# A change to a kernel

A Trainium2 kernel in raw Bass. Each change is traced through the code before it is run; then its result is given, and at the end why.

## The inputs

From the reference program:

~~~python
kernel_name = 'mk_flamingo_gated_d2_seqx_r8_606c4e'
~~~

The reference program's inputs, by name, type and shape:

~~~text
x: float32 [128, 64, 128]
ctx_1024: float32 [128, 64, 128]
mask_1x1xSxS2_ff0: float32 [1, 1, 64, 64]
mask_BxS2_bk1: bool [128, 64]
g_xattn: float32 [2]
g_ffn: float32 [2]
L0_xattn_Wq: float32 [128, 128]
L0_xattn_bq: float32 [128]
L0_xattn_Wk: float32 [128, 128]
L0_xattn_bk: float32 [128]
L0_xattn_Wv: float32 [128, 128]
L0_xattn_bv: float32 [128]
L0_xattn_Wo: float32 [128, 128]
L0_xattn_bo: float32 [128]
L0_ffn_router_w: float32 [8, 128]
L0_ffn_w_fc: float32 [8, 128, 512]
L0_ffn_b_fc: float32 [8, 512]
L0_ffn_w_proj: float32 [8, 512, 128]
L0_ffn_b_proj: float32 [8, 128]
L1_xattn_Wq: float32 [128, 128]
L1_xattn_bq: float32 [128]
L1_xattn_Wk: float32 [128, 128]
L1_xattn_bk: float32 [128]
L1_xattn_Wv: float32 [128, 128]
L1_xattn_bv: float32 [128]
L1_ffn_W1: float32 [512, 128]
L1_ffn_b1: float32 [512]
L1_ffn_W2: float32 [128, 512]
L1_ffn_b2: float32 [128]
~~~

## The kernel

This version passes the check below. Parts that the changes do not touch are left out, as marked.

~~~python
from contextlib import ExitStack
import concourse.bass as bass
from concourse import mybir
ALU = mybir.AluOpType
ACT = mybir.ActivationFunctionType
AX_X = mybir.AxisListType.X
F32 = mybir.dt.float32
F32R = mybir.dt.float32r
BF16 = mybir.dt.bfloat16
U8 = mybir.dt.uint8
U32 = mybir.dt.uint32
P = 128
BATCH, SEQ, DM = 128, 64, 128
NTOK = BATCH * SEQ
TILES = NTOK // P
QUAD = 4
SUPERS = TILES // QUAD
ST = QUAD * P
HEADS, DH = 16, 8
# ... lines 20 to 25 left out
RT = ST
EXPERTS = 8
REGION = NTOK + RT
ETILES = (2 * NTOK + EXPERTS * (RT - 1)) // RT
RW = DM + 4
SPARE = ETILES - 2 * NTOK // RT
PADDED = EXPERTS + SPARE
MAGIC = 12582912.0
HID = 512
CHUNKS = HID // P
CT = 2 * QUAD
# ... lines 37 to 42 stand in the diff
def layer0(nc, ctx, d, g, sb, sem):
    x_sb, stats, ident, tg = g["x_sb"], g["stats"], g["ident"], g["tanh_gates"]
    mean, rstd = g["mean"], g["rstd"]
    tokens_to, weights_to, ball, tables, ends = (g[n] for n in ("tokens_to", "weights_to", "ball", "tables", "ends"))
    wq, wk, wv, wo, bv, bo = (sb(f"a_{n}", [P, DM], F32) for n in ("wq", "wk", "wv", "wo", "bv", "bo"))
    bq, bk = (sb(f"a_{n}", [P, 1], F32) for n in ("bq", "bk"))
    mask = sb("a_mask", [P, SEQ], F32)
    ctx_in = sb("a_ctx_in", [P, CTX_RING, QUAD, DM], F32)
    diff1, var1, nmr = (sb(f"a_{n}", [P, TILES], F32) for n in ("diff1", "var1", "nmr"))
    xn = sb("a_xn", [P, 2, QUAD, DM], F32)
    xn_t = sb("a_xn_t", [P, ST], F32)
    ctx_t = sb("a_ctx_t", [P, ST], F32)
    q_t = sb("a_q_t", [P, 2, ST], F32)
    spread = sb("a_spread", [P, 2, QUAD, ST], F32)
# ... lines 57 to 59 left out
    probs = sb("a_probs", [P, 4, HEADS, SEQ], F32)
    top = sb("a_top", [P, 4, HEADS], F32)
    probs_t = sb("a_probs_t", [P, 2, GROUPS, P], F32)
# ... lines 63 to 69 stand in the diff
    bias_rows = sb("r_bias_rows", [EXPERTS * (CHUNKS + 1), P], F32)
    raw = sb("r_raw", [P, 2, 2, HID], F32)
    parts = sb("r_parts", [P, 2, 4, HID], F32R)
# ... lines 73 to 75 left out
    rows = sb("r_rows", [P, RING, CT, 2, RW], F32)
    x2_t = sb("r_x2_t", [P, QUAD, P], F32)
    logits, work, order, earlier = (sb(f"r_{n}", TE, F32) for n in ("logits", "work", "order", "earlier"))
    hot = sb("r_hot", [P, 2, CT, EXPERTS], F32)
# ... lines 80 to 82 left out
    place = sb("r_place", [P, 2, TILES], U32)
    before, ones = (sb(f"r_{n}", [P, P], BF16) for n in ("before", "ones"))
    total, upto, resets = (sb(f"r_{n}", [P, EXPERTS, CT + 1], F32) for n in ("total", "upto", "resets"))
# ... lines 86 to 97 stand in the diff
    ps_o = ctx.enter_context(nc.psum_tensor("a_ps_o", [P, 512], F32))
    x_in = [sem(f"x_in{n}") for n in range(len(X_LOADS))]
# ... lines 100 to 115 stand in the diff
         "rw_in", "bias_in", "consts", "const_step", "resets_set", "mv_ready", "var2_ready", "rstd2_ready", "nmr2_ready", "row_ready",
         "x2t_ps", "x2t_sb", "l_ps", "l_sb", "small_ps", "small_sb", "hi_done", "lo_done", "weights_out", "first_pick",
         "second_pick", "ratio_ready", "cn_ps", "placed", "gate_set", "ids", "ends_ready", "table_step", "tables_ready",
         "padded"))
# ... lines 120 to 131 stand in the diff
    turn = ps_o[:, TURN_AT:TURN_AT + P]
    def band(i):
        return ps_s[:, i].rearrange("p t k q -> p (t k q)")
    def flat(bank):
        return bank[:].rearrange("p a b -> p (a b)")
    def exps_of(t):
# ... lines 138 to 151 stand in the diff
        def load_x(n):
            first, end = X_LOADS[n]
            sp.dma_start(x_sb[:, first:end, :], x_view[:, first:end, :]).then_inc(x_in[n], 16)
        def load_ctx(n):
            if n >= CTX_RING:
                sp.wait_ge(ct_ps, n - CTX_RING + 1)
            at = QUAD * (n % SUPERS)
# ... lines 159 to 168 stand in the diff
        sp.dma_start(bk[:], d["L0_xattn_bk"].rearrange("(p a) -> p a", a=1)).then_inc(k_in, 16)
        for n in range(1, FIRST // QUAD):
            load_x(n)
        sp.dma_start(wq[:], d["L0_xattn_Wq"]).then_inc(q_in, 16)
        sp.dma_start(bq[:], d["L0_xattn_bq"].rearrange("(p a) -> p a", a=1)).then_inc(q_in, 16)
        for n, name in enumerate(("g_xattn", "g_ffn")):
            sp.dma_start(tg[:, 2 * n:2 * n + 2], d[name].partition_broadcast(P)).then_inc(gates_in, 16)
        for dst, name in ((wv, "Wv"), (wo, "Wo")):
            sp.dma_start(dst[:], d["L0_xattn_" + name]).then_inc(w_in, 16)
        for dst, name in ((bv, "bv"), (bo, "bo")):
# ... lines 179 to 195 left out
        for s in range(0, SUPERS):
            load_ctx(s + CTX_RING)
            e = (s - 3) // 2
            if s % 2 and there(e, EXPERTS):
# ... lines 200 to 207 left out
                sp.dma_start(raw[:, e % 2, 0], d["L0_ffn_w_fc"][e]).then_inc(raw_in[e % 2], 16)
                sp.dma_start(raw[:, e % 2, 1].rearrange("p (a c) -> p a c", c=DM),
                             d["L0_ffn_w_proj"][e].rearrange("(a p) c -> p a c", p=P)).then_inc(raw_in[e % 2], 16)
# ... lines 211 to 217 stand in the diff
        sp.dma_start(weights_to[:, e], parts[:, e % 2].bitcast(F32)).then_inc(weights_out, 16)
        for v in range(SUPERS):
            if v + CTX_RING < SUPERS:
                load_ctx(SUPERS + v + CTX_RING)
# ... lines 222 to 236 stand in the diff
        pool.wait_ge(ident_step, 1)
        pool.affine_select(out=ident[:], in_=ident[:], compare_op=ALU.not_equal, fill=1.0, base=0,
                           pattern=[[-1, P]], channel_multiplier=1).then_inc(ident_step, 1)
        for u in range(2):
            pool.memset(vals[u][:], 0.0).then_inc(vals_set, 1)
        pool.wait_ge(vals_set, 2)
        for u in range(2):
            for r in range(2):
                column = vals[u][SEQ * r:SEQ * r + SEQ].rearrange("p t b (g w) -> p (t b g) w", w=2 * VW)
                pool.memset(column[:, :, VW * r + DH], 1.0).then_inc(ones_set, 1)
        pool.wait_ge(ones_set, 4)
        pool.wait_ge(w_in, 16 * 6)
# ... lines 249 to 268 stand in the diff
                          allow_small_or_imprecise_dtypes=True).then_inc(consts, 1)
                pool.iota(tnum[:], pattern=[[1, ETILES]], base=0, channel_multiplier=0,
                          allow_small_or_imprecise_dtypes=True).then_inc(consts, 1)
                pool.iota(base[:], pattern=[[REGION, EXPERTS]], base=0, channel_multiplier=0,
                          allow_small_or_imprecise_dtypes=True).then_inc(consts, 1)
                pool.iota(total[:, :, 0], pattern=[[REGION, EXPERTS]], base=0, channel_multiplier=0,
                          allow_small_or_imprecise_dtypes=True).then_inc(consts, 1)
            if nth == 3:
                every = rows[:].rearrange("p r t k w -> p (r t) k w")
                for k in range(2):
                    pool.iota(every[:, :, k, DM], pattern=[[2 * P, RING * CT]], base=k, channel_multiplier=2,
                              allow_small_or_imprecise_dtypes=True).then_inc(ids, 1)
                    pool.memset(every[:, :, k, DM + 2:RW], 0.0).then_inc(ids, 1)
        for s in STEPS:
            for j in range(QUAD):
                t = s * QUAD + j
                m = s - 2
                if there(t, TILES):
                    pool.wait_ge(top_ready, t + 1)
                    pool.tensor_tensor(probs[:, j], probs[:, j], top[:, j].unsqueeze(2).broadcast_to([P, HEADS, SEQ]),
                                       ALU.subtract).then_inc(shifted, 1)
                if there(m, SUPERS) and j == 0:
                    four = slice(QUAD * m, QUAD * m + QUAD)
                    pool.wait_ge(mv_ready, QUAD * m + QUAD)
                    if m == 0:
                        pool.wait_ge(consts, 2)
# ... lines 295 to 306 stand in the diff
                if j == 0 and s % 2 == 0 and RING <= c < NCH:
                    pool.wait_ge(sent[c % RING], rows_sent(c - RING))
                    pool.tensor_scalar(rows[:, c % RING, :, :, DM], rows[:, c % RING, :, :, DM],
                                       2.0 * P * CT * RING, 1.0, ALU.add, ALU.mult).then_inc(ids, 1)
                q = t - SCATTER_LAG
                if there(q, TILES):
                    c = q // CT
                    if q % CT == 0:
                        pool.wait_ge(row_ready, CT * c + CT)
                        pool.wait_ge(placed, PLACE_OPS * c + PLACE_OPS)
# ... lines 317 to 325 left out
    def _(act):
        def spread_keys(n, heads_of):
            for k in heads_of:
                act.activation(spread[:, n % 2, k], flat(ps_1), ACT.Identity,
                               bias=own_bk[:, k:k + 1], scale=own[:, k:k + 1]).then_inc(k_sb, 1)
# ... lines 331 to 338 left out
        def copy_context(n):
            act.wait_ge(ct_ps, n + 1)
            act.activation(ctx_t[:], flat(ps_1), ACT.Copy).then_inc(ct_sb, 1)
# ... lines 342 to 354 left out
        copy_context(0)
        normalise(0, range(QUAD))
        act.wait_ge(q_in, 32)
        act.activation(bq[:], bq[:], ACT.Copy, scale=DH ** -0.5).then_inc(bq_set, 1)
        act.wait_ge(own_set, 2)
        act.wait_ge(k_ps, 1)
# ... lines 361 to 366 left out
        act.wait_ge(gates_in, 32)
        act.activation(tg[:], tg[:], ACT.Tanh).then_inc(gates_ready, 1)
# ... lines 369 to 375 stand in the diff
                act.wait_ge(v1_ps, v - 1)
            else:
                act.wait_ge(v_ps, SUPERS)
# ... lines 379 to 395 stand in the diff
            for h in range(2):
                act.wait_ge(pt_ps, t * 2 - 3 + h)
                act.activation(probs_t[:, j % 2, 4 * h:4 * h + 4, :], ps_pt[h][:], ACT.Exp).then_inc(pt_sb, 1)
        def copy_heads(t):
            act.wait_ge(ot_ps, t - 2)
            act.activation(heads_t[:], turn, ACT.Copy).then_inc(ot_sb, 1)
        def token_rows(m, ks):
# ... lines 403 to 406 left out
            for k in ks:
                t2 = QUAD * m + k
                act.activation(rows[:, r, QUAD * (m % 2) + k, :, 0:DM],
                               x_sb[:, t2].unsqueeze(1).broadcast_to([P, 2, DM]), ACT.Identity,
                               bias=nmr2[:, t2:t2 + 1], scale=rstd2[:, t2:t2 + 1]).then_inc(row_ready, 1)
# ... lines 412 to 418 left out
        def copy_x2(m):
# ... lines 420 to 422 left out
            act.activation(x2_t[:], ps_pt[0][:], ACT.Copy).then_inc(x2t_sb, 1)
        def high_parts(e):
# ... lines 425 to 428 left out
            act.activation(hi, raw[:, e % 2], ACT.Copy).then_inc(hi_done, 1)
# ... lines 430 to 434 left out
        for s in STEPS:
            n, m = s + 1, s - 2
# ... lines 437 to 451 stand in the diff
                    high_parts(s // 2)
                if j == 0 and there(s + 2, SUPERS):
# ... lines 454 to 456 left out
                if j == 1 and there(n, SUPERS):
                    act.wait_ge(k_ps, n + 1)
# ... lines 459 to 461 left out
                if j == 2 and there(m, SUPERS):
                    token_rows(m, range(QUAD))
# ... lines 464 to 470 stand in the diff
                if t == TILES:
                    next_context(0)
                v = next_of(t)
                if v is not None:
                    if v == 0:
                        act.wait_ge(kv_in, 64)
                    if v + 1 < SUPERS:
# ... lines 478 to 486 stand in the diff
            for t in range(2):
                for i in range(BANDS):
                    for b in range(2):
                        at = slice(P * (j + t) + SEQ * b, P * (j + t) + SEQ * b + SEQ)
                        quarter = slice(32 * i, 32 * i + 32)
                        mm = pe.matmul(ps_s[SEQ * b:SEQ * b + SEQ, i, t], q_t[quarter, u, at], spread[quarter, u, :, at],
                                       start=True, stop=True)
            return mm
        def transpose_context(n):
            pe.wait_ge(loaded[n % CTX_RING], 16 * (n // CTX_RING) + 16)
            if n:
                pe.wait_ge(v_sb, n * 4)
            for k in range(QUAD):
                mm = pe.transpose(ps_1[:, k], ctx_in[:, n % CTX_RING, k, :], ident[:])
            mm.then_inc(ct_ps, 1)
# ... lines 502 to 506 left out
        def keys(n):
# ... lines 508 to 512 left out
        def values(n):
            pe.wait_ge(k_sb, n * 4 + 4)
            for k in range(QUAD):
                mm = pe.matmul(ps_1[:, k], ctx_t[:, P * k:P * k + P], wv[:], start=True, stop=True)
            mm.then_inc(v_ps, 1)
# ... lines 518 to 558 left out
        def router(m):
            pe.wait_ge(x2t_sb, m + 1)
            if m:
                pe.wait_ge(l_sb, m)
            for k in range(QUAD):
                at = LOGITS_AT + 32 * (m % 2) + EXPERTS * k
                mm = pe.matmul(ps_o[:, at:at + EXPERTS], x2_t[:, k], rw_t[:], start=True, stop=True)
            mm.then_inc(l_ps, 1)
        def counts(c):
            pe.wait_ge(second_pick, SECOND_OPS * c + SECOND_OPS)
            for at, sums in ((0, before), (1, ones)):
                mm = pe.matmul(ps_o[:, COUNTS_AT + 64 * at:COUNTS_AT + 64 * at + 64], sums[:],
                               chosen[:].rearrange("p t e -> p (t e)"), start=True, stop=True)
            mm.then_inc(cn_ps, 1)
        for s in STEPS:
            n, u, m = s + 1, s % 2, s - 2
            for j in range(QUAD):
                t = s * QUAD + j
                if there(t, TILES) and j % 2 == 0:
                    if j == 0:
                        pe.wait_ge(q_sb, s + 1)
                        pe.wait_ge(k_sb, s * 4 + 4)
                    if t >= 2:
                        pe.wait_ge(s_sb, t)
                    scores(j, u).then_inc(s_ps, 1)
                if t - 4 >= 0:
                    pe.wait_ge(o_sb, min(t - 3, TILES))
# ... lines 586 to 600 stand in the diff
                    for gr in range(GROUPS):
                        for b in range(2):
                            cols = slice(2 * VW * gr, 2 * VW * gr + 2 * VW)
                            mm = pe.matmul(ps_o[SEQ * b:SEQ * b + SEQ, cols],
# ... lines 605 to 611 stand in the diff
                    pe.wait_ge(shifted, t - 1)
                    if t - 2 >= 1:
                        pe.wait_ge(pt_sb, t * 2 - 4)
                    if (j == 1 or t == 2) and there(n, SUPERS):
                        pe.wait_ge(xt_sb, n + 1)
                    if j == 2 and s == 1:
                        pe.wait_ge(small_sb, 3)
                    if j == 3 and there(n, SUPERS):
                        pe.wait_ge(q_sb, n + 1)
                    if j == 0 and there(s - 3, SUPERS):
                        pe.wait_ge(x2t_sb, s - 2)
                    for h in range(2):
                        for k in range(4):
                            mm = pe.transpose(ps_pt[h][:, k, :],
# ... lines 626 to 637 stand in the diff
                    pe.wait_ge(o_sb, t - 2)
                    pe.transpose(turn, heads[:].rearrange("p h e -> p (h e)"), ident[:]).then_inc(ot_ps, 1)
                if j == 0 and there(n, SUPERS):
                    if t - 2 >= 0:
                        pe.wait_ge(pt_sb, t * 2 - 3)
# ... lines 643 to 654 stand in the diff
                if t == TILES:
                    next_context(0)
# ... lines 657 to 664 left out
    def _(dve):
        def row_stats(n):
            first, end = X_LOADS[n]
# ... lines 668 to 694 left out
        def first_choice(c):
            at = FIRST_OPS * c
            if c == 0:
                dve.wait_ge(consts, CONSTS)
            dve.wait_ge(l_sb, 2 * c + 2)
            dve.tensor_reduce(best[:, 0], logits[:], AX_X, ALU.max).then_inc(first_pick, 1)
            dve.wait_ge(first_pick, at + 1)
            dve.tensor_tensor(hot[:, 0], logits[:], wide(best[:, 0]), ALU.is_equal).then_inc(first_pick, 1)
            dve.wait_ge(first_pick, at + 2)
            dve.tensor_tensor(hot[:, 0], hot[:, 0], order[:], ALU.mult).then_inc(first_pick, 1)
            dve.wait_ge(first_pick, at + 3)
            dve.tensor_reduce(pick[:], hot[:, 0], AX_X, ALU.max).then_inc(first_pick, 1)
            dve.wait_ge(first_pick, at + 4)
            dve.tensor_tensor(hot[:, 0], order[:], wide(pick[:]), ALU.is_equal).then_inc(first_pick, 1)
        def second_choice(c):
            at = SECOND_OPS * c
            dve.wait_ge(first_pick, FIRST_OPS * c + FIRST_OPS)
            dve.scalar_tensor_tensor(out=work[:], in0=hot[:, 0], scalar=-FMAX, in1=logits[:], op0=ALU.mult, op1=ALU.add)\
                .then_inc(second_pick, 1)
            dve.wait_ge(second_pick, at + 1)
            dve.tensor_reduce(best[:, 1], work[:], AX_X, ALU.max).then_inc(second_pick, 1)
            dve.wait_ge(second_pick, at + 2)
            dve.tensor_tensor(hot[:, 1], work[:], wide(best[:, 1]), ALU.is_equal).then_inc(second_pick, 1)
            if c:
                dve.wait_ge(ratio_ready, c)
            dve.tensor_tensor(diff[:], best[:, 1], best[:, 0], ALU.subtract).then_inc(second_pick, 1)
            dve.wait_ge(second_pick, at + 3)
            dve.tensor_tensor(hot[:, 1], hot[:, 1], order[:], ALU.mult).then_inc(second_pick, 1)
            dve.wait_ge(second_pick, at + 5)
            dve.tensor_reduce(pick[:], hot[:, 1], AX_X, ALU.max).then_inc(second_pick, 1)
            dve.wait_ge(second_pick, at + 6)
            dve.tensor_tensor(hot[:, 1], order[:], wide(pick[:]), ALU.is_equal).then_inc(second_pick, 1)
            dve.wait_ge(second_pick, at + 7)
            if c:
                dve.wait_ge(cn_ps, c)
            dve.tensor_tensor(chosen[:], hot[:, 0], hot[:, 1], ALU.add).then_inc(second_pick, 1)
        def take_counts(c):
            counts = [ps_o[:, COUNTS_AT + 64 * a:COUNTS_AT + 64 * a + 64].rearrange("p (t e) -> p t e", e=EXPERTS)
# ... lines 733 to 751 left out
        def gates(c):
            at = GATE_OPS * c
            r = c % RING
            if c == 0:
                dve.wait_ge(gates_ready, 1)
            dve.wait_ge(ratio_ready, c + 1)
            dve.tensor_scalar(inv[:], ratio[:], 1.0, None, ALU.add).then_inc(gate_set, 1)
            dve.wait_ge(gate_set, at + 1)
            dve.reciprocal(inv[:], inv[:]).then_inc(gate_set, 1)
            dve.wait_ge(gate_set, at + 2)
            if c >= RING:
                dve.wait_ge(sent[r], rows_sent(c - RING))
            dve.tensor_scalar(rows[:, r, :, 0, DM + 1], inv[:], tg[:, 2:3], None, ALU.mult).then_inc(gate_set, 1)
            dve.wait_ge(gate_set, at + 3)
            dve.tensor_tensor(rows[:, r, :, 1, DM + 1], rows[:, r, :, 0, DM + 1], ratio[:], ALU.mult).then_inc(gate_set, 1)
# ... lines 767 to 778 left out
        def values(s):
            if s == 0:
                dve.wait_ge(ones_set, 4)
                dve.wait_ge(w_in, 16 * 6)
            dve.wait_ge(v_ps, s + 1)
            if s >= 2:
                dve.wait_ge(o_ps, (s - 1) * QUAD)
            for b in range(2):
                for r in range(2):
                    src = ps_1[SEQ * b:SEQ * b + SEQ].rearrange("p t (g r e) -> p t g r e", r=2, e=DH)
                    bias = bv[SEQ * b:SEQ * b + SEQ].rearrange("p (g r e) -> p g r e", r=2, e=DH)
                    out = vals[s % 2][SEQ * r:SEQ * r + SEQ, :, b].rearrange("p t (g w) -> p t g w", w=2 * VW)
                    dve.tensor_tensor(out[:, :, :, VW * r:VW * r + DH], src[:, :, :, r],
                                      bias[:, :, r].unsqueeze(1).broadcast_to([SEQ, QUAD, GROUPS, DH]),
                                      ALU.add).then_inc(v_sb, 1)
        def take_logits(m):
# ... lines 795 to 797 left out
            dve.tensor_copy(logits[:, QUAD * (m % 2):QUAD * (m % 2) + QUAD].rearrange("p t e -> p (t e)"),
                            ps_o[:, LOGITS_AT + 32 * (m % 2):LOGITS_AT + 32 * (m % 2) + 32]).then_inc(l_sb, 1)
        def row_offsets(m):
            four = slice(QUAD * m, QUAD * m + QUAD)
# ... lines 802 to 823 stand in the diff
                    if t >= 4:
                        dve.wait_ge(pt_ps, t * 2 - 6)
                    dve.tensor_tensor(probs[:, j].rearrange("p (i k) q -> p i k q", i=BANDS), ps_s[:, :, j % 2],
                                      mask[:].unsqueeze(1).unsqueeze(1).broadcast_to([P, BANDS, QUAD, SEQ]),
                                      ALU.subtract).then_inc(s_sb, 1)
                if there(t - 3, TILES):
                    dve.wait_ge(o_ps, t - 2)
                    if t - 3 >= 1:
# ... lines 832 to 873 stand in the diff
                if s == 0 and j == 1:
                    for n in range(FIRST // QUAD, len(X_LOADS)):
                        row_stats(n)
                    variances(slice(FIRST, TILES), 1)
                if s == 0 and j == 3:
                    scales(slice(FIRST, TILES), 1)
                    dve.wait_ge(resets_set, 1)
                    dve.memset(resets[:, :, 0], 0.0).then_inc(resets_set, 1)
                v = next_of(t)
                if v is not None:
# ... lines 884 to 918 stand in the diff
    with eng.Fori(0, (SUPERS - peeled - 2) // 2) as i:
        step(i * 2 + peeled, 0)
# ... lines 921 to 923 left out
def there(n, count):
    return not isinstance(n, int) or 0 <= n < count
def later(n, least):
    return not isinstance(n, int) or n >= least
def row(x, tile):
    return x[:, bass.ds(tile, 1), :].rearrange("p a c -> p (a c)")
BATCHES = ((0, 1), (1, 2), (2, 3), (3, 7), (7, 11), (11, 16))
SUMS_ON_DVE = 5
TWO_LOADS = ((0, 1), (1, 2), (2, 3), (3, 5), (5, 7), (7, 10), (10, 13), (13, 16))
def layer1_attention(nc, ctx, d, g, sb, sem):
    x_sb, ident, tg = g["x_sb"], g["ident"], g["tanh_gates"]
# ... lines 935 to 945 left out
    keys_t, vals = sb("c_keys_t", [P, 2, ST], F32), sb("c_vals", [P, 2, QUAD, DM], F32)
# ... lines 947 to 954 left out
    probs = sb("c_probs", [P, 2, QUAD, P], F32)
# ... lines 956 to 958 left out
    def bank(name):
        return ctx.enter_context(nc.psum_tensor(name, [P, QUAD, P], F32))
# ... lines 961 to 973 left out
     pt_ps, pt_sb, o_ps, gain_ready, x_out, stats_out, warmed) = (sem("c_" + n) for n in names)
# ... lines 975 to 983 left out
    def _(sp):
        def load_two(n):
            first, end = TWO_LOADS[n]
# ... lines 987 to 1185 left out
    def _(dve):
# ... lines 1187 to 1205 left out
        def step(s, batch=None):
# ... lines 1207 to 1218 left out
            if p >= 0:
                dve.wait_ge(gain_ready, p + 1)
                dve.wait_ge(o_ps, p + 1)
                for k in range(QUAD):
                    xs = x_sb[:, p * QUAD + k]
# ... lines 1224 to 1267 left out
def layer1_ffn(nc, ctx, d, g, sb, sem):
    x_sb, ident, tg = g["x_sb"], g["ident"], g["tanh_gates"]
# ... lines 1270 to 1290 left out
    scales = scale_buffers(sb, sem, "last")
    def qscale(dve, q, amax, namin, step, at):
        def then(ins, wait=True):
            nonlocal at
            at += 1
            ins.then_inc(step, 1)
            if wait:
                dve.wait_ge(step, at)
# ... lines 1299 to 1308 left out
    def bank(name):
        return ctx.enter_context(nc.psum_tensor(name, [P, CHUNKS, P], F32))
# ... lines 1311 to 1321 left out
     h_scale, x_less, b2_added, t_ready, c_ready, hq_ready, y_ps, x_out, stored, warmed) = (sem("d_" + n) for n in names)
# ... lines 1323 to 1338 left out
    def _(pool):
# ... lines 1340 to 1353 left out
        def add_bias(n):
            four = slice(n * QUAD, n * QUAD + QUAD)
            pool.tensor_tensor(x_sb[:, four, :], x_sb[:, four, :], b2[:].unsqueeze(1).broadcast_to([P, QUAD, DM]),
                               ALU.add).then_inc(b2_added, 1)
# ... lines 1358 to 1373 left out
    def _(act):
# ... lines 1375 to 1382 left out
        def evict_x(n):
# ... lines 1384 to 1386 left out
            act.activation(xqt[:, n % 2], ps_x[:].rearrange("p a b -> p (a b)"), ACT.Identity,
                           bias=qs[0][:, 9:10]).then_inc(xt_sb, 1)
# ... lines 1389 to 1392 left out
        for s in range(SUPERS):
            if s + 2 < SUPERS:
                round_x(s + 2)
            for c in range(CHUNKS):
                act.wait_ge(h_ps, s * 4 + c + 1)
                act.activation(hid[:, s, c, :], ps_h[c][:].rearrange("p a b -> p (a b)"), ACT.Gelu,
                               bias=b1[:, c:c + 1], scale=outscale[:, 0:1]).then_inc(h_sb, 1)
# ... lines 1400 to 1463 left out
        at = qscale(dve, qs[0], peaks[:, 0:1], peaks[:, 1:2], qstep, 0)
# ... lines 1465 to 1477 left out
        at = qscale(dve, qs[1], hps[:, 0:1], hps[:, 1:2], qstep, at)
# ... lines 1479 to 1504 left out
def experts(nc, ctx, d, g, sb, sem):
    ident = g["ident"]
    tokens_to, weights_to, ball, tables, results = (
        g[n] for n in ("tokens_to", "weights_to", "ball", "tables", "results"))
    NR = RT // P
    ROWS, SETS = 6, 3
    weights = sb("e_weights", [P, SETS, 4, HID], F32R)
    rows_in = sb("e_rows", [P, ROWS, NR, RW], F32)
    bias = sb("e_bias", [P, ROWS, CHUNKS + 1], F32)
# ... lines 1514 to 1518 left out
    to = sb("e_to", [P, 2, NR], U32)
# ... lines 1520 to 1524 left out
    (xt_ps, xt_hi, xt_lo, h_ps, h_sb, h_hi, h_lo, h_used, yt_sb, yr_ps, to_ready, y_sb) = (sem("e_" + n) for n in names)
# ... lines 1526 to 1528 left out
    with nc.Block() as block:
        @block.sync
        def _(sp):
            for n in range(ETILES):
# ... lines 1533 to 1537 left out
                first = sp.value_load(tables[0:1, 0, n:n + 1], min_val=0, max_val=EXPERTS * REGION + (SPARE - 1) * RT)
# ... lines 1539 to 1674 left out
    stats, mean, rstd = (g[n][:, tiles] for n in ("stats", "mean", "rstd"))
# ... lines 1676 to 1698 left out
def flamingo(nc, d, stages=None):
    with ExitStack() as whole:
        g = {
            "x_sb": whole.enter_context(nc.sbuf_tensor("x_sb", [P, TILES, DM], F32)),
            "stats": whole.enter_context(nc.sbuf_tensor("stats", [P, TILES, 6], F32)),
            "mean": whole.enter_context(nc.sbuf_tensor("mean", [P, TILES], F32)),
            "rstd": whole.enter_context(nc.sbuf_tensor("rstd", [P, TILES], F32)),
            "ext": whole.enter_context(nc.sbuf_tensor("ext", [P, 2, TILES], F32)),
            "wscale": whole.enter_context(nc.sbuf_tensor("wscale", [P, 2], F32)),
            "ident": whole.enter_context(nc.sbuf_tensor("ident", [P, P], F32)),
            "tanh_gates": whole.enter_context(nc.sbuf_tensor("tanh_gates", [P, 4], F32)),
            "ball": whole.enter_context(nc.sbuf_tensor("ball", [P, EXPERTS, CHUNKS + 1], F32)),
            "tables": whole.enter_context(nc.sbuf_tensor("tables", [1, 2, ETILES], U32)),
            "ends": whole.enter_context(nc.sbuf_tensor("ends", [1, EXPERTS], U32)),
# ... lines 1713 to 1719 left out
                def sb(name, shape, dt):
                    return shared.enter_context(nc.sbuf_tensor(name, shape, dt))
                def sem(name):
                    group_sems.append(nc.alloc_semaphore(name=name))
                    return group_sems[-1]
# ... lines 1725 to 1750 left out
~~~

## The check

Each version is built for the chip and then run in the instruction-level simulator with its race detector on. The run must end, and the outputs must be finite and agree with the reference within bounds. A version can fail by a data race, a semaphore race, a deadlock, NaN or inf, wrong values, a read of memory that it has not written, or a refusal by the build. The simulator fills memory that was never written with NaN and refuses most reads of bytes that still belong to an earlier tile.

## Change 1, to the kernel above

~~~diff
--- before.py
+++ after.py
@@ -37,6 +37,7 @@
 NCH = TILES // CT
 RING = 4
 CTX_RING = 4
+STAGED = 8
 FIRST = 3 * QUAD
 X_LOADS = [(t, t + QUAD) for t in range(0, FIRST, QUAD)] + [(t, t + 13) for t in range(FIRST, TILES, 13)]
 TURN_AT, LOGITS_AT, COUNTS_AT = 144, 272, 336
@@ -63,7 +64,7 @@
     rsum = sb("a_rsum", [P, HEADS], F32)
     heads = sb("a_heads", [P, HEADS, DH], F32)
     heads_t = sb("a_heads_t", [P, P], F32)
-    gated = sb("a_gated", [P, QUAD, DM], F32)
+    one = sb("a_one", [1, P], F32)
     TE = [P, CT, EXPERTS]
     rw = sb("r_rw", [EXPERTS, DM], F32)
     rw_t = sb("r_rw_t", [P, EXPERTS], F32)
@@ -86,12 +87,11 @@
     base, count, ntile, tile_end, skip = (sb(f"r_{n}", [P, EXPERTS], F32)
                                           for n in ("base", "count", "ntile", "tile_end", "skip"))
     tnum, trow, texp, past = (sb(f"r_{n}", [P, ETILES], F32) for n in ("tnum", "trow", "texp", "past"))
-    zeros = sb("r_zeros", [P, DM], F32)
-    pad = sb("r_pad", [P, PADDED, RT // P, RW - DM], F32)
+    pad = sb("r_pad", [P, RT // P, RW], F32)
     wk1, wv1, bv1 = (sb(f"n_{n}", [P, DM], F32) for n in ("wk1", "wv1", "bv1"))
     bk1 = sb("n_bk1", [P, 1], F32)
-    keys1 = sb("n_keys1", [P, 2, ST], F32)
-    values1 = sb("n_values1", [P, 2, QUAD, DM], F32)
+    keys1 = spread[:].rearrange("p u k t -> p (u k) t")
+    values1 = probs[:].rearrange("p j (h k) c -> p (j h) (k c)", h=2)
     ps_s = ctx.enter_context(nc.psum_tensor("a_ps_s", [P, BANDS, 2, QUAD, SEQ], F32))
     ps_pt = [ctx.enter_context(nc.psum_tensor(f"a_ps_pt{j}", [P, 4, P], F32)) for j in range(2)]
     ps_1 = ctx.enter_context(nc.psum_tensor("a_ps_1", [P, QUAD, P], F32))
@@ -100,16 +100,15 @@
     raw_in = [sem(f"r_raw_in{u}") for u in range(2)]
     sent = [sem(f"r_sent{r}") for r in range(RING)]
     loaded = [sem(f"a_loaded{b}") for b in range(CTX_RING)]
-    keys_out, values_out = ([sem(f"n_{n}_out{u}") for u in range(2)] for n in ("keys", "values"))
+    keys_out, values_out = ([sem(f"n_{n}_out{u}") for u in range(STAGED)] for n in ("keys", "values"))
     (gates_in, q_in, k_in, w_in, ident_step, gates_ready, bq_set, own_set, stats1, step1, var_ready, std_ready,
-     rstd_ready, nmr_ready, vals_set, ones_set, mask_set, bo_set, xn_ready, bo_added, xt_ps, ct_ps, xt_sb, ct_sb, q_ps,
+     rstd_ready, nmr_ready, vals_set, ones_set, mask_set, bo_set, xn_ready, xt_ps, ct_ps, xt_sb, ct_sb, q_ps,
      k_ps, q_sb, k_sb, v_ps, v_sb, s_ps, s_sb, top_ready, shifted, pt_ps, pt_sb, o_ps, rsum_ready, o_sb, ot_ps, ot_sb,
-     y_sb, x_out, stats2) = (sem("a_" + n) for n in (
+     y_sb, stats2) = (sem("a_" + n) for n in (
          "gates_in", "q_in", "k_in", "w_in", "ident_step", "gates_ready", "bq_set", "own_set", "stats1", "step1",
          "var_ready", "std_ready", "rstd_ready", "nmr_ready", "vals_set", "ones_set", "mask_set", "bo_set", "xn_ready",
-         "bo_added", "xt_ps", "ct_ps", "xt_sb", "ct_sb", "q_ps", "k_ps", "q_sb", "k_sb", "v_ps", "v_sb", "s_ps", "s_sb",
-         "top_ready", "shifted", "pt_ps", "pt_sb", "o_ps", "rsum_ready", "o_sb", "ot_ps", "ot_sb", "y_sb",
-         "x_out", "stats2"))
+         "xt_ps", "ct_ps", "xt_sb", "ct_sb", "q_ps", "k_ps", "q_sb", "k_sb", "v_ps", "v_sb", "s_ps", "s_sb",
+         "top_ready", "shifted", "pt_ps", "pt_sb", "o_ps", "rsum_ready", "o_sb", "ot_ps", "ot_sb", "y_sb", "stats2"))
     (rw_in, bias_in, consts, const_step, resets_set, mv_ready, var2_ready, rstd2_ready, nmr2_ready, row_ready, x2t_ps, x2t_sb, l_ps,
      l_sb, small_ps, small_sb, hi_done, lo_done, weights_out, first_pick, second_pick, ratio_ready, cn_ps, placed, gate_set,
      ids, ends_ready, table_step, tables_ready, padded) = (sem("r_" + n) for n in (
@@ -120,12 +119,13 @@
     (kv_in, k1_ps, k1_sb, v1_ps, v1_raw, v1_sb) = (sem("n_" + n) for n in (
         "kv_in", "k1_ps", "k1_sb", "v1_ps", "v1_raw", "v1_sb"))
     FIRST_OPS, SECOND_OPS, PLACE_OPS, GATE_OPS = 5, 8, 7, 4
-    CONSTS = 10
+    CONSTS = 9
     ctx_view = d["ctx_1024"].rearrange("(a b) s c -> (b s) a c", b=2)
     x_view = d["x"].rearrange("(a b) s c -> (b s) a c", b=2)
     STEPS = range(0, SUPERS + 6)
-    NEXT_SLOTS = (65, 66, 67, 69, 70, 71, 74, 75, 76, 78, 79, 80, 81, 82, 83, 84)
-    SCATTER_LAG = 23
+    NEXT_SLOTS = (65, 66, 67, 68, 69, 70, 71) + tuple(range(75, 84))
+    SCATTER_LAG = 20
+    PADS_AT, TABLES_AT = 8, 75
     def next_of(t):
         return NEXT_SLOTS.index(t) if t in NEXT_SLOTS else None
     context1 = (ctx_t, xn_t)
@@ -138,14 +138,11 @@
         return 2 * min(t + 1, TILES)
     def rows_sent(c):
         return 16 * 2 * CT * (c // RING + 1)
-    def padding(eng, n, first):
-        for columns, src in ((slice(0, DM), zeros[:].unsqueeze(1).broadcast_to([P, RT // P, DM])),
-                             (slice(DM, RW), pad[:, n])):
-            eng.dma_start(tokens_to[bass.ds(first, RT), columns].rearrange("(p r) w -> p r w", p=P), src)\
-                .then_inc(padded, 16)
+    def padding(eng, first):
+        eng.dma_start(tokens_to[bass.ds(first, RT), :].rearrange("(p r) w -> p r w", p=P), pad[:]).then_inc(padded, 16)
     def padding_of(eng, e):
         end = eng.value_load(ends[0:1, e:e + 1], min_val=e * REGION, max_val=e * REGION + NTOK)
-        padding(eng, SPARE + e, end)
+        padding(eng, end)
     block = ctx.enter_context(nc.Block())
     @block.sync
     def _(sp):
@@ -159,10 +156,11 @@
             sp.dma_start(ctx_in[:, n % CTX_RING], ctx_view[:, at:at + QUAD, :]).then_inc(loaded[n % CTX_RING], 16)
         def store_keys(v):
             sp.wait_ge(k1_sb, v + 1)
-            sp.dma_start(g["keys_t"][:, ST * v:ST * v + ST], keys1[:, v % 2]).then_inc(keys_out[v % 2], 16)
+            sp.dma_start(g["keys_t"][:, ST * v:ST * v + ST], keys1[:, v % STAGED]).then_inc(keys_out[v % STAGED], 16)
         def store_values(v):
             sp.wait_ge(v1_sb, v + 1)
-            sp.dma_start(g["values"][:, QUAD * v:QUAD * v + QUAD, :], values1[:, v % 2]).then_inc(values_out[v % 2], 16)
+            sp.dma_start(g["values"][:, QUAD * v:QUAD * v + QUAD, :].rearrange("p k c -> p (k c)"), values1[:, v % STAGED])\
+                .then_inc(values_out[v % STAGED], 16)
         load_x(0)
         load_ctx(0)
         sp.dma_start(wk[:], d["L0_xattn_Wk"]).then_inc(k_in, 16)
@@ -211,7 +209,7 @@
             if s == 4:
                 sp.wait_ge(consts, CONSTS)
                 for n in range(SPARE):
-                    padding(sp, n, EXPERTS * REGION + n * RT)
+                    padding(sp, EXPERTS * REGION + n * RT)
         e = EXPERTS - 1
         sp.wait_ge(lo_done, e + 1)
         sp.wait_ge(weights_out, 16 * e)
@@ -222,15 +220,17 @@
             store_keys(v)
             if v:
                 store_values(v - 1)
+            e = v - PADS_AT
+            if e == 0:
+                sp.wait_ge(ends_ready, 1)
+            if there(e, EXPERTS):
+                padding_of(sp, e)
         store_values(SUPERS - 1)
-        sp.wait_ge(ends_ready, 1)
-        for e in range(0, EXPERTS, 2):
-            padding_of(sp, e)
-        sp.wait_ge(padded, 32 * PADDED)
+        sp.wait_ge(padded, 16 * PADDED)
         sp.wait_ge(weights_out, 16 * EXPERTS)
-        for u in range(2):
-            sp.wait_ge(keys_out[u], 16 * SUPERS // 2)
-            sp.wait_ge(values_out[u], 16 * SUPERS // 2)
+        for u in range(STAGED):
+            sp.wait_ge(keys_out[u], 16 * SUPERS // STAGED)
+            sp.wait_ge(values_out[u], 16 * SUPERS // STAGED)
     @block.gpsimd
     def _(pool):
         pool.memset(ident[:], 0.0).then_inc(ident_step, 1)
@@ -249,20 +249,21 @@
         pool.tensor_scalar(mask[:], mask[:], FMAX, None, ALU.mult).then_inc(mask_set, 1)
         pool.wait_ge(gates_ready, 1)
         pool.tensor_scalar(bo[:], bo[:], tg[:, 0:1], None, ALU.mult).then_inc(bo_set, 1)
-        pool.wait_ge(bo_set, 1)
+        pool.tensor_scalar(wo[:], wo[:], tg[:, 0:1], None, ALU.mult).then_inc(bo_set, 1)
+        pool.memset(one[:], 1.0).then_inc(bo_set, 1)
+        pool.wait_ge(bo_set, 3)
         def routing_consts(nth):
             if nth == 0:
                 pool.memset(power[:, 0], LN_EPS).then_inc(consts, 1)
                 pool.memset(power[:, 1], -0.5).then_inc(consts, 1)
                 pool.memset(before[:], 1.0).then_inc(const_step, 1)
                 pool.memset(ones[:], 1.0).then_inc(consts, 1)
-                pool.memset(zeros[:], 0.0).then_inc(consts, 1)
             if nth == 1:
                 pool.memset(pad[:], 0.0).then_inc(const_step, 1)
                 pool.wait_ge(const_step, 2)
                 pool.affine_select(out=before[:], in_=before[:], compare_op=ALU.is_gt, fill=0.0, base=0,
                                    pattern=[[1, P]], channel_multiplier=-1).then_inc(consts, 1)
-                pool.iota(pad[:, :, :, 0], pattern=[[RT, PADDED], [1, RT // P]], base=2 * NTOK,
+                pool.iota(pad[:, :, DM], pattern=[[1, RT // P]], base=2 * NTOK,
                           channel_multiplier=RT // P, allow_small_or_imprecise_dtypes=True).then_inc(consts, 1)
             if nth == 2:
                 pool.iota(order[:], pattern=[[0, CT], [-1, EXPERTS]], base=EXPERTS, channel_multiplier=0,
@@ -295,12 +296,6 @@
                     pool.tensor_tensor(rstd2[:, four], mv[:, four, 1], power[:, 0], ALU.add).then_inc(var2_ready, 1)
                     pool.wait_ge(var2_ready, m + 1)
                     pool.tensor_tensor(rstd2[:, four], rstd2[:, four], power[:, 1], ALU.pow).then_inc(rstd2_ready, 1)
-                if there(t - 4, TILES) and j % 2:
-                    pool.wait_ge(y_sb, t - 3)
-                    if j == 1:
-                        pool.wait_ge(bo_added, s)
-                    xs = x_sb[:, t - 5:t - 3, :]
-                    pool.tensor_tensor(xs, xs, gated[:, j - 1:j + 1], ALU.add).then_inc(x_out, 1)
                 if s == 1:
                     routing_consts(j)
                 c = s // 2 - 1
@@ -369,7 +364,7 @@
         act.wait_ge(gates_ready, 1)
         def tanh_values(v):
             act.wait_ge(v1_raw, v + 1)
-            act.activation(values1[:, v % 2], values1[:, v % 2], ACT.Tanh).then_inc(v1_sb, 1)
+            act.activation(values1[:, v % STAGED], values1[:, v % STAGED], ACT.Tanh).then_inc(v1_sb, 1)
         def next_context(v):
             act.wait_ge(ct_ps, SUPERS + v + 1)
             if v >= 2:
@@ -379,17 +374,15 @@
             act.activation(context1[v % 2][:], band(0), ACT.Copy).then_inc(ct_sb, 1)
         def next_keys(v):
             act.wait_ge(k1_ps, v + 1)
-            if v >= 2:
-                act.wait_ge(keys_out[v % 2], 16 * (v // 2))
-            act.activation(keys1[:, v % 2], band(1), ACT.Identity, bias=bk1[:, 0:1]).then_inc(k1_sb, 1)
+            if v >= STAGED:
+                act.wait_ge(keys_out[v % STAGED], 16 * (v // STAGED))
+            act.activation(keys1[:, v % STAGED], band(1), ACT.Identity, bias=bk1[:, 0:1]).then_inc(k1_sb, 1)
             if v:
                 tanh_values(v - 1)
-        def gate(t, j):
+        def updated_x(t):
             act.wait_ge(o_ps, t - 2)
             act.wait_ge(o_sb, min(t - 2, TILES))
-            if t - 4 >= 4:
-                act.wait_ge(x_out, t // 2 - 3)
-            act.activation(gated[:, j], turn, ACT.Identity, scale=tg[:, 0:1]).then_inc(y_sb, 1)
+            act.activation(x_sb[:, t - 4], turn, ACT.Copy).then_inc(y_sb, 1)
         def exponentials(t, j):
             if t - 2 >= 2:
                 act.wait_ge(o_ps, t - 3)
@@ -437,15 +430,14 @@
             for j in range(QUAD):
                 t = s * QUAD + j
                 if there(t - 4, TILES):
-                    gate(t, j)
+                    updated_x(t)
                 if there(t - 2, TILES):
                     exponentials(t, j)
-                if j == 0 and there(n, SUPERS):
-                    copy_context(n)
                 if there(t - 3, TILES):
                     copy_heads(t)
                 if j == 0 and there(n, SUPERS):
                     copy_x(n)
+                    copy_context(n)
                 if j == 0 and s == 0:
                     std(slice(FIRST, TILES), 1)
                 if j == 0 and s % 2 and there(s // 2, EXPERTS):
@@ -464,7 +456,7 @@
                 if j == 3 and there(m, SUPERS):
                     copy_x2(m)
                 c = (s - 4) // 2
-                if j == 3 and s % 2 == 0 and there(c, NCH):
+                if j == 1 and s % 2 == 0 and there(c, NCH):
                     second_weights(c)
                 if j == 3 and there(s + 2, SUPERS):
                     normalise(s + 2, (2, 3))
@@ -478,9 +470,6 @@
                         next_context(v + 1)
                     next_keys(v)
         tanh_values(SUPERS - 1)
-        act.wait_ge(ends_ready, 1)
-        for e in range(1, EXPERTS, 2):
-            padding_of(act, e)
     @block.tensor
     def _(pe):
         def scores(j, u):
@@ -586,15 +575,14 @@
                     pe.wait_ge(ot_sb, min(t - 3, TILES))
                 if t - 5 >= 0:
                     pe.wait_ge(y_sb, min(t - 4, TILES))
-                if j == 1:
-                    c = (s - 5) // 2
-                    if s >= 7:
-                        pe.wait_ge(placed, PLACE_OPS * min((s - 7) // 2, NCH - 1) + 2)
-                    if s % 2 and there(c, NCH):
-                        pe.wait_ge(l_sb, min(s - 3, SUPERS))
-                        counts(c)
-                    if there(s - 3, SUPERS):
-                        router(s - 3)
+                c = (s - 4) // 2
+                if j == 0 and s >= 5:
+                    pe.wait_ge(placed, PLACE_OPS * min((s - 5) // 2, NCH - 1) + 2)
+                if j == 0 and there(s - 3, SUPERS):
+                    router(s - 3)
+                if j == 2 and s % 2 == 0 and there(c, NCH):
+                    pe.wait_ge(l_sb, min(s - 2, SUPERS))
+                    counts(c)
                 if there(t - 3, TILES):
                     pe.wait_ge(v_sb, (t - 3) // QUAD * 4 + 4)
                     pe.wait_ge(pt_sb, t * 2 - 4)
@@ -605,7 +593,11 @@
                                            probs_t[:, (j + 1) % 2, gr, SEQ * b:SEQ * b + SEQ],
                                            vals[(t - 3) // QUAD % 2][:, (j + 1) % 4, b, cols], start=True, stop=True)
                 if there(t - 4, TILES):
-                    mm = pe.matmul(turn, heads_t[:], wo[:], start=True, stop=True)
+                    if t == 4:
+                        pe.wait_ge(bo_set, 3)
+                    pe.matmul(turn, ident[:], x_sb[:, t - 4], start=True, stop=False)
+                    pe.matmul(turn, one[:], bo[0:1], start=False, stop=False)
+                    mm = pe.matmul(turn, heads_t[:], wo[:], start=False, stop=True)
                 if there(t - 3, TILES + 1):
                     mm.then_inc(o_ps, 1)
                 if there(t - 2, TILES):
@@ -626,12 +618,8 @@
                                               probs[:, (j + 2) % 4, 8 * h + 2 * k:8 * h + 2 * k + 2]
                                               .rearrange("p j k -> p (j k)"), ident[:])
                         mm.then_inc(pt_ps, 1)
-                if j == 0 and there(n, SUPERS):
-                    transpose_context(n)
                 if j == 1 and there(n, SUPERS):
                     keys(n)
-                if j == 3 and there(n, SUPERS):
-                    values(n)
                 if there(t - 3, TILES):
                     if there(t - 4, TILES):
                         pe.wait_ge(y_sb, t - 3)
@@ -643,12 +631,14 @@
                     else:
                         pe.wait_ge(q_sb, 1)
                     transpose_x(n)
+                    transpose_context(n)
                 if j == 1 and s == 1:
                     pe.wait_ge(pt_sb, t * 2 - 3)
                     small_transposes(t)
                 if j == 2 and there(n, SUPERS):
                     pe.wait_ge(pt_sb, t * 2 - 3)
                     queries(n)
+                    values(n)
                 if j == 3 and there(m, SUPERS):
                     pe.wait_ge(pt_sb, exps_of(t - 2) - 1)
                     transpose_x2(m)
@@ -802,22 +792,41 @@
             dve.wait_ge(rstd2_ready, m + 1)
             dve.scalar_tensor_tensor(out=nmr2[:, four], in0=mv[:, four, 0], scalar=-1.0, in1=rstd2[:, four],
                                      op0=ALU.mult, op1=ALU.mult).then_inc(nmr2_ready, 1)
-        def add_bias(n):
-            if n == 0:
-                dve.wait_ge(bo_set, 1)
-            dve.wait_ge(xn_ready, QUAD * n + QUAD)
-            xs = x_sb[:, QUAD * n:QUAD * n + QUAD, :]
-            dve.tensor_tensor(xs, xs, bo[:].unsqueeze(1).broadcast_to([P, QUAD, DM]), ALU.add).then_inc(bo_added, 1)
         def low_parts(e):
             dve.wait_ge(hi_done, e + 1)
             own_parts = parts[:, e % 2].rearrange("p (k w) n -> p k w n", w=2)
             dve.tensor_tensor(own_parts[:, :, 1], raw[:, e % 2], own_parts[:, :, 0].bitcast(F32), ALU.subtract)\
                 .then_inc(lo_done, 1)
+        def place_tables():
+            at = 0
+            def then(ins):
+                nonlocal at
+                at += 1
+                ins.then_inc(table_step, 1)
+                dve.wait_ge(table_step, at)
+            dve.wait_ge(placed, PLACE_OPS * NCH)
+            dve.tensor_copy(ends[:], total[0:1, :, 0]).then_inc(ends_ready, 1)
+            then(dve.tensor_tensor(count[:], total[:, :, 0], base[:], ALU.subtract))
+            then(dve.tensor_scalar(ntile[:], count[:], 1.0 / RT, (RT - 1.0) / RT - 0.5 + 0.5 / RT, ALU.mult, ALU.add))
+            then(dve.tensor_scalar(ntile[:], ntile[:], MAGIC, MAGIC, ALU.add, ALU.subtract))
+            then(dve.memset(skip[:], 1.0))
+            then(dve.tensor_tensor_scan(tile_end[:], skip[:], ntile[:], 0.0, ALU.mult, ALU.add))
+            then(dve.tensor_scalar(skip[:], ntile[:], -float(RT), float(REGION), ALU.mult, ALU.add))
+            then(dve.tensor_scalar(trow[:], tnum[:], float(RT), None, ALU.mult))
+            then(dve.memset(texp[:], 0.0))
+            for e in range(EXPERTS):
+                then(dve.tensor_scalar(past[:], tnum[:], tile_end[:, e:e + 1], None, ALU.is_ge))
+                then(dve.scalar_tensor_tensor(out=trow[:], in0=past[:], scalar=skip[:, e:e + 1], in1=trow[:],
+                                              op0=ALU.mult, op1=ALU.add))
+                then(dve.tensor_tensor(texp[:], texp[:], past[:], ALU.add))
+            then(dve.tensor_scalar(texp[:], texp[:], EXPERTS - 1.0, None, ALU.min))
+            dve.tensor_copy(tables[0:1, 0], trow[0:1, :]).then_inc(tables_ready, 1)
+            dve.tensor_copy(tables[0:1, 1], texp[0:1, :]).then_inc(tables_ready, 1)
         for s in STEPS:
             for j in range(QUAD):
                 t = s * QUAD + j
-                if j == 0 and there(s, SUPERS):
-                    values(s)
+                if t == 0:
+                    values(0)
                 m = s - 2
                 if there(t, TILES):
                     dve.wait_ge(s_ps, s * 2 + j // 2 + 1)
@@ -832,42 +841,38 @@
                         dve.wait_ge(ot_ps, t - 3)
                     o = ps_o[:, 0:VB].rearrange("p (h w) -> p h w", w=VW)
                     dve.reciprocal(rsum[:], o[:, :, DH]).then_inc(rsum_ready, 1)
-                c = (s - 5) // 2
-                if j == 1 and there(s - 3, SUPERS):
+                if j == 0 and there(s - 3, SUPERS):
                     take_logits(s - 3)
-                if j == 1 and s % 2 and there(c, NCH):
+                c = (s - 4) // 2
+                if j == 2 and s % 2 == 0 and there(c, NCH):
                     take_counts(c)
                 if there(t - 3, TILES):
                     dve.wait_ge(rsum_ready, t - 2)
                     dve.tensor_tensor(heads[:], o[:, :, 0:DH], rsum[:].unsqueeze(2).broadcast_to([P, HEADS, DH]),
                                       ALU.mult).then_inc(o_sb, 1)
-                if there(t - 5, TILES) and j % 2 == 0:
-                    dve.wait_ge(x_out, t // 2 - 2)
-                    for k in range(2):
-                        dve.bn_stats(stats[:, t - 6 + k], x_sb[:, t - 6 + k]).then_inc(stats2, 1)
+                if there(t - 5, TILES):
+                    dve.wait_ge(y_sb, t - 4)
+                    dve.bn_stats(stats[:, t - 5], x_sb[:, t - 5]).then_inc(stats2, 1)
                 if j == 0 and there(m, SUPERS):
                     dve.wait_ge(stats2, QUAD * m + QUAD)
                     for k in range(QUAD):
                         dve.bn_aggr(mv[:, QUAD * m + k], stats[:, QUAD * m + k]).then_inc(mv_ready, 1)
-                if s % 2 and there(c, NCH):
+                if s % 2 == 0 and there(c, NCH):
+                    if j == 0:
+                        first_choice(c)
                     if j == 1:
+                        second_choice(c)
+                    if j == 2:
                         places(c)
-                    if j == 2:
-                        gates(c)
-                c = (s - 4) // 2
-                if s % 2 == 0 and there(c, NCH):
-                    if j == 1:
-                        first_choice(c)
-                    if j == 2:
-                        second_choice(c)
+                c = (s - 5) // 2
+                if j == 0 and s % 2 and there(c, NCH):
+                    gates(c)
                 if j == 1 and there(m, SUPERS):
                     row_offsets(m)
-                if j == 2 and s == 0:
-                    add_bias(0)
                 if j == 3 and there(s + 1, SUPERS):
-                    add_bias(s + 1)
-                if j == 3 and s % 2 and there(s // 2, EXPERTS):
-                    low_parts(s // 2)
+                    values(s + 1)
+                if j == 1 and s % 2 == 0 and there((s - 2) // 2, EXPERTS):
+                    low_parts((s - 2) // 2)
                 if there(t, TILES):
                     dve.wait_ge(s_sb, t + 1)
                     dve.tensor_reduce(top[:, j], probs[:, j], AX_X, ALU.max).then_inc(top_ready, 1)
@@ -884,35 +889,13 @@
                     if v == 0:
                         dve.wait_ge(kv_in, 64)
                     dve.wait_ge(v1_ps, v + 1)
-                    if v >= 2:
-                        dve.wait_ge(values_out[v % 2], 16 * (v // 2))
-                    dve.tensor_tensor(values1[:, v % 2],
+                    if v >= STAGED:
+                        dve.wait_ge(values_out[v % STAGED], 16 * (v // STAGED))
+                    dve.tensor_tensor(values1[:, v % STAGED].rearrange("p (k c) -> p k c", c=DM),
                                       band(2 + v % 2).rearrange("p (k c) -> p k c", c=DM),
                                       bv1[:].unsqueeze(1).broadcast_to([P, QUAD, DM]), ALU.add).then_inc(v1_raw, 1)
-        at = 0
-        def then(ins):
-            nonlocal at
-            at += 1
-            ins.then_inc(table_step, 1)
-            dve.wait_ge(table_step, at)
-        dve.wait_ge(placed, PLACE_OPS * NCH)
-        dve.tensor_copy(ends[:], total[0:1, :, 0]).then_inc(ends_ready, 1)
-        then(dve.tensor_tensor(count[:], total[:, :, 0], base[:], ALU.subtract))
-        then(dve.tensor_scalar(ntile[:], count[:], 1.0 / RT, (RT - 1.0) / RT - 0.5 + 0.5 / RT, ALU.mult, ALU.add))
-        then(dve.tensor_scalar(ntile[:], ntile[:], MAGIC, MAGIC, ALU.add, ALU.subtract))
-        then(dve.memset(skip[:], 1.0))
-        then(dve.tensor_tensor_scan(tile_end[:], skip[:], ntile[:], 0.0, ALU.mult, ALU.add))
-        then(dve.tensor_scalar(skip[:], ntile[:], -float(RT), float(REGION), ALU.mult, ALU.add))
-        then(dve.tensor_scalar(trow[:], tnum[:], float(RT), None, ALU.mult))
-        then(dve.memset(texp[:], 0.0))
-        for e in range(EXPERTS):
-            then(dve.tensor_scalar(past[:], tnum[:], tile_end[:, e:e + 1], None, ALU.is_ge))
-            then(dve.scalar_tensor_tensor(out=trow[:], in0=past[:], scalar=skip[:, e:e + 1], in1=trow[:],
-                                          op0=ALU.mult, op1=ALU.add))
-            then(dve.tensor_tensor(texp[:], texp[:], past[:], ALU.add))
-        then(dve.tensor_scalar(texp[:], texp[:], EXPERTS - 1.0, None, ALU.min))
-        dve.tensor_copy(tables[0:1, 0], trow[0:1, :]).then_inc(tables_ready, 1)
-        dve.tensor_copy(tables[0:1, 1], texp[0:1, :]).then_inc(tables_ready, 1)
+                if t == TABLES_AT:
+                    place_tables()
 def sweep(eng, step, peeled=2):
     for s in range(-2, peeled):
         step(s, s % 2)
~~~

### Trace

1. Hunks in order.
- `STAGED = 8` is new.
- `gated` goes and `one` [1,128] comes. `zeros` goes and `pad` becomes [P,4,132].
- `keys1` becomes a view of `spread`, and `values1` a view of `probs`, eight slots each.
- `keys_out` and `values_out` become eight semaphores each. `bo_added` and `x_out` go, and `CONSTS` becomes 9.
- `NEXT_SLOTS`, `SCATTER_LAG = 20`, `PADS_AT = 8` and `TABLES_AT = 75` change timing.
- `padding` is one DMA, all on SP, the experts' blocks inside the v loop.
- Pool scales `wo`, sets `one`, and loses the residual add.
- ACT writes `x_sb` straight from `turn`, reorders `copy_context`, and moves `second_weights`.
- PE adds identity and bias matmuls into `turn`, and moves `router`, `counts`, `transpose_context` and `values`.
- DVE moves `values`, `take_logits`, `take_counts`, the choices, `gates`, `low_parts` and the tables.

2. Names and constants. The semaphore tuple and its strings drop the same entries in the same places. `consts` increments: two `power`, `ones`, `before`, the `pad` iota, `order`, `tnum`, `base`, `total`. That is nine, equal to `CONSTS`. The `pad` iota comes after `pool.wait_ge(const_step, 2)`, so the memset is complete. `padded` gets 7 spare plus 8 expert DMAs: SPARE = 39 - 32 = 7, PADDED = 15, and the wait is 16*15. It closes.

3. Views. `probs` [P,4,16,64] as `p (j h) (k c)` has strides 512 and 1, giving eight slots of 512. `spread` gives eight of 512. Both groupings merge. Is the old content dead? Key slots 4 to 7 lie in `spread` u=1, last read by scores at t=62; `next_keys` waits `k1_ps`, produced by later PE work. Value slots 6 and 7 lie in `probs` j=3, tile 63, last transposed at PE t=65; they are written at t=71 and t=75 after `v1_ps` 7 and 8. Slot 0 at t=65 holds tile 60, transposed at t=62. Matmuls complete in program order by the Trainium skill's TensorE page, so a later PE semaphore covers these reads. Pool's subtractions were waited on by PE through `shifted`.

4. Slot reuse. v=8 waits `keys_out[0]` and `values_out[0]` at 16, meaning the stores of v=0. Each semaphore belongs to one slot, so no other DMA can fill its count. The final wait is 16*16//8 = 32, two stores per slot.

5. Does SP deadlock at v=8 on `ends_ready`? By then SP has loaded context 28 and stored keys 8 and values 7. DVE at t=75 handles v=7, then `place_tables` waits `placed` 56. `places(7)` runs at s=18, j=2, which is t=74. Its logits come from `router(15)` at t=72, `take_logits(15)` at t=72 precedes `first_choice(7)`, and `counts(7)` is at t=74. None needs SP beyond v=8, so the wait ends. All later `padding_of` calls follow that one wait on SP.

6. Residual in PSUM. The identity matmul uses `start=True`, the next two use `start=False`, and no other group runs between them on PE. The starting clear covers the bank, as the skill's PSUM page says, but the finished `o` columns keep their data. `one[:]` [1,128] with `bo[0:1]` gives K=1 and output [128,128]. `pe.wait_ge(bo_set, 3)` at t=4 covers the scaled `bo`, the scaled `wo` and `one`. Scaling `wo` and `bo` by the gate gives the old x + gate*y + gate*bo.

7. `x_sb` ordering. PE reads tile t-4, then `o_ps` reaches t-2, and ACT writes it under that wait. Normalisation of that tile fed the attention chain, so it precedes the write. `updated_x(t)` makes `y_sb` t-3. DVE reads tile t-5 under `wait_ge(y_sb, t - 4)`, which is ACT's step t-1. At t=5 that is tile 0 with count 1; at t=68 tile 63 with 64. `mv` at t=4s needs `stats2` 4s-4; `bn_stats` of tile 4s-5 has just given exactly that.

8. The `ps_o` bank. At j=2 of s=4, PE does `counts(0)`, then the `o` group and `turn`; DVE reaches `take_counts` only after `o_ps`. PE's next write there waits `o_sb`, whose DVE instruction follows the count reads, and ACT's `updated_x` also waits `o_sb`. At s=2c+5, j=0, PE waits `placed` 7c+2 before `router`. At t=68, with no `o` group left, `o_sb`, `ot_sb` and `y_sb` are all required at 64. No collision appears.

9. The `ps_1` chain. `transpose_context(n)` at j=0 waits `v_sb` 4n, from DVE `values(n-1)`, now one step earlier at j=3. `keys` follows at j=1, and `values` at j=2 waits `k_sb`. Could this block ACT? `spread_keys` starts after ACT's j=1 wait; its call (line 459) is left out, but it stands before ACT's j=2 work and PE has by then issued all that ACT waits on at j=2. `vals` reuse: `values(s')` at t=4s'-1 waits `o_ps` 4s'-4, given by PE at t=4s'-2.

10. Router stages. For c: picks at t=8c+16 and 8c+17, counts and places at 8c+18, gates at 8c+20, scatter at 8c+20. `row_ready` 8c+8 comes at t=8c+14. Pool first waits `top_ready`, and DVE runs `gates` before that, so there is no cycle. `second_weights` follows ACT's j=1 heads copy, whose producers precede `second_choice` on DVE. `low_parts(e)` at s=2e+2 follows `high_parts(e)` at s=2e+1 and is ahead of SP's wait at s=2e+3. The last is at s=16, and PE's first next contexts are already loaded.

11. Pad ids. Formerly `[RT, PADDED]` made each pad block's ids distinct; now every block carries 16384 to 16895. Two adjacent spare tiles in `experts` may therefore scatter to the same result rows. The DMA page says DMAs are unordered without a semaphore. The stores and any bounds handling are in omitted lines, so whether those writes overlap in flight is open. The rows lie past the 2*NTOK real ones, so the values should not matter.

12. Weighing. The printed waits close the aliases, the bank and the loop cycles. The riskiest new access is DVE's write of `values1` over `probs`, closed by `dve.wait_ge(v1_ps, v + 1)`. The remaining doubt is step 11, a possible DRAM race in unprinted lines. The forecast is a pass.

Verdict before the run: it passes the check (chance of passing: 66 in 100).

### Result

The version failed with a data race.

~~~text
RaceCondition: Single-core race (core 0)
WRITE(m_results) without proper synchronization with prior op WRITE(m_results) that updates e_sent0 to 1120, but this WRITE only waited on e_sent0 >= 1088 since its last clear or decrement (32 increments before that are not counted). Both are SDMA packets (numbered per (queue, engine) ring, over the whole run, in the order their producers registered them): prior is packet #265 on SWDGE queue 0 (qPoolDynamic) engine 6; current is packet #268 on SWDGE queue 0 (qPoolDynamic) engine 0: different SDMA engines of one queue, and nothing but a waited semaphore orders packets across engines. Remedy: wa [cut]
Prior Instruction I-10051 :  PL DMACopy out=[dt.float32@m_results_set:[[128, 24064], [1, 128]]] in=[dt.float32@e_y_set+128:[[1024, 128], [1, 128]], dt.uint32@e_to_set+1:[[8, 128], [1, 1]], R[Pool_last_index_10049]] queue=qPoolDynamic mode=Copy oob_is_err=True cce_op=AluOpType.bypass single_packet=False ant_dge_precooked=False  update:S[e_sent0]+=16
Current Instruction I-10067 :  PL DMACopy out=[dt.float32@m_results_set:[[128, 24064], [1, 128]]] in=[dt.float32@e_y_set+512:[[1024, 128], [1, 128]], dt.uint32@e_to_set+4:[[8, 128], [1, 1]], R[Pool_last_index_10065]] queue=qPoolDynamic mode=Copy oob_is_err=True cce_op=AluOpType.bypass single_packet=False ant_dge_precooked=False  update:S[e_sent1]+=16
~~~

## Trying a fix

Step 11 found it: I-10051 (`e_to_set+1`, `e_sent0` to 1120) and I-10067 (`e_to_set+4`) write `m_results` while only 1088 is waited for. The message is cut at "wa". Each pad block needs its own ids; restoring the small id table and `zeros` avoids fifteen full blocks.

~~~diff
--- before.py
+++ after.py
@@ -88,5 +88,6 @@
                                           for n in ("base", "count", "ntile", "tile_end", "skip"))
     tnum, trow, texp, past = (sb(f"r_{n}", [P, ETILES], F32) for n in ("tnum", "trow", "texp", "past"))
-    pad = sb("r_pad", [P, RT // P, RW], F32)
+    zeros = sb("r_zeros", [P, DM], F32)
+    pad = sb("r_pad", [P, PADDED, RT // P, RW - DM], F32)
     wk1, wv1, bv1 = (sb(f"n_{n}", [P, DM], F32) for n in ("wk1", "wv1", "bv1"))
     bk1 = sb("n_bk1", [P, 1], F32)
@@ -120,5 +121,5 @@
         "kv_in", "k1_ps", "k1_sb", "v1_ps", "v1_raw", "v1_sb"))
     FIRST_OPS, SECOND_OPS, PLACE_OPS, GATE_OPS = 5, 8, 7, 4
-    CONSTS = 9
+    CONSTS = 10
     ctx_view = d["ctx_1024"].rearrange("(a b) s c -> (b s) a c", b=2)
     x_view = d["x"].rearrange("(a b) s c -> (b s) a c", b=2)
@@ -139,9 +140,12 @@
     def rows_sent(c):
         return 16 * 2 * CT * (c // RING + 1)
-    def padding(eng, first):
-        eng.dma_start(tokens_to[bass.ds(first, RT), :].rearrange("(p r) w -> p r w", p=P), pad[:]).then_inc(padded, 16)
+    def padding(eng, n, first):
+        for columns, src in ((slice(0, DM), zeros[:].unsqueeze(1).broadcast_to([P, RT // P, DM])),
+                             (slice(DM, RW), pad[:, n])):
+            eng.dma_start(tokens_to[bass.ds(first, RT), columns].rearrange("(p r) w -> p r w", p=P), src)\
+                .then_inc(padded, 16)
     def padding_of(eng, e):
         end = eng.value_load(ends[0:1, e:e + 1], min_val=e * REGION, max_val=e * REGION + NTOK)
-        padding(eng, end)
+        padding(eng, SPARE + e, end)
     block = ctx.enter_context(nc.Block())
     @block.sync
@@ -210,5 +214,5 @@
                 sp.wait_ge(consts, CONSTS)
                 for n in range(SPARE):
-                    padding(sp, EXPERTS * REGION + n * RT)
+                    padding(sp, n, EXPERTS * REGION + n * RT)
         e = EXPERTS - 1
         sp.wait_ge(lo_done, e + 1)
@@ -227,5 +231,5 @@
                 padding_of(sp, e)
         store_values(SUPERS - 1)
-        sp.wait_ge(padded, 16 * PADDED)
+        sp.wait_ge(padded, 32 * PADDED)
         sp.wait_ge(weights_out, 16 * EXPERTS)
         for u in range(STAGED):
@@ -259,4 +263,5 @@
                 pool.memset(before[:], 1.0).then_inc(const_step, 1)
                 pool.memset(ones[:], 1.0).then_inc(consts, 1)
+                pool.memset(zeros[:], 0.0).then_inc(consts, 1)
             if nth == 1:
                 pool.memset(pad[:], 0.0).then_inc(const_step, 1)
@@ -264,5 +269,5 @@
                 pool.affine_select(out=before[:], in_=before[:], compare_op=ALU.is_gt, fill=0.0, base=0,
                                    pattern=[[1, P]], channel_multiplier=-1).then_inc(consts, 1)
-                pool.iota(pad[:, :, DM], pattern=[[1, RT // P]], base=2 * NTOK,
+                pool.iota(pad[:, :, :, 0], pattern=[[RT, PADDED], [1, RT // P]], base=2 * NTOK,
                           channel_multiplier=RT // P, allow_small_or_imprecise_dtypes=True).then_inc(consts, 1)
             if nth == 2:
~~~

Fifteen blocks of 512 distinct ids fill rows 16384 to 24063, exactly within the 24064 rows of `m_results`, so no two scatters share a row. `consts` reaches 10 and `padded` 480, as waited. The two tiles take 1472 bytes per partition against 2112 for the wide `pad`. The message came from the experts phase, so layer 0 had run; layer 1 and the final values remain the main risk. A pass is likely. Chance of passing: 88 in 100.

The patched version passed the check.

The pass confirms that filler ids distinct per block remove the reported race and leave no second fault for the check to find; the patched version was not run on a chip. It cures the fault and adds no wait to the scatters. It gives up the single padding DMA and the removal of `zeros`, but keeps all padding on SP, the experts' blocks inside the v loop. The scatters' own lines are left out, so a cure by waits between them cannot be weighed here.

## Why change 1 failed

The rule stands in the message: "nothing but a waited semaphore orders packets across engines". Scatters that can be in flight together must therefore name different rows. Before the change `pattern=[[RT, PADDED], [1, RT // P]]` ensured that for filler: block n carried the 512 ids from 16384 + 512n.

On a chip the DMA page also leaves such writes unordered. Whether harm follows is open: real ids stay below 16384, but the lines that read `results` are left out (not run).

The trace in hindsight. Step 11 reached the cause, then weighed it only by "so the values should not matter", which does not answer a race, and step 12 wrongly forecast a pass. The check fails on a race whatever the values are. The diff itself showed that the removed term `[RT, PADDED]` had kept the blocks apart, and no other printed line orders two filler scatters.

Step 11's pair, two adjacent spare tiles, does share rows, but it is probably not the pair in the message. Two spare tiles, if loaded in the `(p r)` layout of `padding`, share ids only at equal columns, while the message pairs columns 1 and 0. An expert's block starts at `end`, which need not be a multiple of 4, so its ids can shift between columns; that case was not worked out.

On a recount, the nine `consts` of step 2, the 32 per store semaphore of step 4 and the `t` values of step 10 hold.

To carry over. When a change merges filler blocks that carry scatter indices, check that the indices stay distinct across every DMA that can be in flight together; equal or unused values do not excuse unordered writes to one row.
